# A change to a kernel

A Trainium2 kernel in Tile for eight cores. Each change is traced through the code before it is run; then its result is given, and at the end why.

## The inputs

From the reference program:

~~~python
kernel_name = 'mk_decoder_postln_d1_seqx_r4_3c8a14'
~~~

The reference program's inputs, by name, type and shape, before any split over the cores:

~~~text
x: bfloat16 [16, 128, 256]
ctx_1024: bfloat16 [16, 128, 256]
L0_attn_wq: bfloat16 [16, 256, 16]
L0_attn_bq: bfloat16 [16, 1, 16]
L0_attn_wk: bfloat16 [16, 256, 16]
L0_attn_bk: bfloat16 [16, 1, 16]
L0_attn_wv: bfloat16 [16, 256, 16]
L0_attn_bv: bfloat16 [16, 1, 16]
L0_attn_wo: bfloat16 [256, 256]
L0_attn_bo: bfloat16 [256]
L0_xattn_w: bfloat16 [256]
L0_xattn_u: bfloat16 [256]
L0_ffn_Wg: bfloat16 [8, 256]
L0_ffn_W1: bfloat16 [8, 256, 1024]
L0_ffn_b1: bfloat16 [8, 1024]
L0_ffn_W2: bfloat16 [8, 1024, 256]
L0_ffn_b2: bfloat16 [8, 256]
~~~

## The kernel

This version passes the check below.

~~~python
import math
import concourse.bass as bass
import concourse.tile as tile
from concourse import mybir
F32 = mybir.dt.float32
BF = mybir.dt.bfloat16
ALU = mybir.AluOpType
ACT = mybir.ActivationFunctionType
AX = mybir.AxisListType
P = 128
NB = 2
NE = 8
SPLIT = 3
EPS = 1e-5
def input_shard_spec():
    allc = ("core_a", "core_b", "hbm")
    return {"x": (allc, None, None), "ctx_1024": (allc, None, None)}
def kernel(tc, ins, outs):
    nc = tc.nc
    out = outs[0]
    x, ctx = ins["x"], ins["ctx_1024"]
    wq, wk, wv = ins["L0_attn_wq"], ins["L0_attn_wk"], ins["L0_attn_wv"]
    bq, bk, bv = ins["L0_attn_bq"], ins["L0_attn_bk"], ins["L0_attn_bv"]
    wo, bo = ins["L0_attn_wo"], ins["L0_attn_bo"]
    xw, xu = ins["L0_xattn_w"], ins["L0_xattn_u"]
    Wg, W1, b1, W2, b2 = (ins["L0_ffn_" + k] for k in ("Wg", "W1", "b1", "W2", "b2"))
    with (
        tc.sbuf_pool(name="const", bufs=1) as cp,
        tc.sbuf_pool(name="wts", bufs=1) as wp,
        tc.sbuf_pool(name="work", bufs=1) as sp,
        tc.sbuf_pool(name="gel", bufs=3) as gp,
        tc.psum_pool(name="ps", bufs=1) as pp,
    ):
        def psum(k, shape, dt=F32):
            return pp.tile(shape, dt, name=f"bank{k}", tag=f"bank{k}")
        def sb(shape, dt, name):
            return sp.tile(shape, dt, name=name)
        bqk_row = cp.tile([P, 2, 256], BF, name="bqk_row")
        bvo_row = cp.tile([P, 2, 256], BF, name="bvo_row")
        jt = cp.tile([P, 256], BF, name="jt")
        nhalf = cp.tile([P, 1], F32, name="nhalf")
        e0 = cp.tile([P, P], BF, name="e0")
        ident = cp.tile([P, P], BF, name="ident")
        nident = cp.tile([P, P], BF, name="nident")
        identf = cp.tile([P, P], F32, name="identf")
        for t_, v in ((ident, 1.0), (nident, -1.0), (identf, 1.0)):
            nc.gpsimd.memset(t_[:], 0.0)
            nc.gpsimd.affine_select(out=t_[:], in_=t_[:], compare_op=ALU.not_equal, fill=v,
                                    base=0, pattern=[[-1, P]], channel_multiplier=1)
        x_sb = [sb([P, 256], BF, f"x_sb{b}") for b in range(NB)]
        wq_sb, wk_sb, wv_sb = (sb([P, 16, 2, 16], BF, n) for n in ("wq_sb", "wk_sb", "wv_sb"))
        svB = sb([4, P], BF, "svB")
        ctx_sb = sb([P, NB, 256], BF, "ctx_sb")
        wo_sb = sb([P, 2, 256], BF, "wo_sb")
        w1_sb = [wp.tile([P, 2, 1024], BF, name=f"w1_{e}") for e in range(NE)]
        w2_sb = [wp.tile([P, 8, 256], BF, name=f"w2_{e}") for e in range(NE)]
        wg_sb = sb([NE, 256], BF, "wg_sb")
        b1_sb = sb([64, P], BF, "b1_sb")
        b2_sb = sb([NE, 256], BF, "b2_sb")
        def load_qkv(eng, dst, src):
            eng.dma_start(out=dst[:].rearrange("p h j e -> p h (j e)"), in_=src.rearrange("h (p j) e -> p h (j e)", j=2))
        def setup():
            nc.vector.memset(nhalf[:], -0.5)
            nc.vector.memset(bqk_row[:], 0.0)
            nc.vector.memset(jt[:], 0.0)
            nc.vector.memset(bvo_row[:], 0.0)
            nc.vector.memset(e0[:], 0.0)
            nc.vector.memset(e0[0:1, :], 1.0)
        def loads():
            nc.sync.dma_start(out=x_sb[0][:], in_=x[0])
            load_qkv(nc.scalar, wk_sb, wk)
            nc.sync.dma_start(out=bqk_row[0:1, 1, :], in_=bk.rearrange("h o e -> o (h e)"))
            load_qkv(nc.scalar, wq_sb, wq)
            nc.sync.dma_start(out=bqk_row[0:1, 0, :], in_=bq.rearrange("h o e -> o (h e)"))
            nc.sync.dma_start(out=x_sb[1][:], in_=x[1])
            load_qkv(nc.sync, wv_sb, wv)
            nc.sync.dma_start(out=bvo_row[0:1, 0, :], in_=bv.rearrange("h o e -> o (h e)"))
            nc.sync.dma_start(out=wo_sb[:], in_=wo.rearrange("(c p) i -> p c i", p=P))
            nc.sync.dma_start(out=bvo_row[0:1, 1, :], in_=bo.rearrange("(o d) -> o d", o=1))
            nc.sync.dma_start(out=ctx_sb[:], in_=ctx.rearrange("b t d -> t b d"))
            for e in range(NE):
                nc.sync.dma_start(out=w1_sb[e][:], in_=W1[e].rearrange("(k p) f -> p k f", p=P))
                if e == 0:
                    nc.sync.dma_start(out=b1_sb[:], in_=b1.rearrange("e (f p) -> (e f) p", p=P))
                    nc.sync.dma_start(out=wg_sb[:], in_=Wg[:, :])
                    nc.sync.dma_start(out=b2_sb[:], in_=b2[:, :])
                nc.sync.dma_start(out=w2_sb[e][:], in_=W2[e].rearrange("(f p) d -> p f d", p=P))
        nc.gpsimd.dma_start(out=svB[0:2, :], in_=xw.rearrange("(c p) -> c p", c=2))
        nc.gpsimd.dma_start(out=svB[2:4, :], in_=xu.rearrange("(c p) -> c p", c=2))
        mask = cp.tile([P, 2], F32, name="mask")
        warm = cp.tile([P, 1], F32, name="warm")
        ebase = cp.tile([P, NE], F32, name="ebase")
        nc.gpsimd.memset(ebase[:], math.e)
        v1 = [sb([P, 16, 17], BF, f"v1_{b}") for b in range(NB)]
        for b in range(NB):
            nc.gpsimd.memset(v1[b][:, :, 16:17], 1.0)
        tm1 = cp.tile([P, P], F32, name="tm1")
        nc.gpsimd.iota(tm1[:, 1:P], pattern=[[1, P - 1]], base=0, channel_multiplier=0,
                       allow_small_or_imprecise_dtypes=True)
        nc.gpsimd.memset(tm1[:, 0:1], 0.0)
        As = [sb([P, 2, P], BF, f"As{b}") for b in range(NB)]
        Bs = [sb([P, 2, P], BF, f"Bs{b}") for b in range(NB)]
        st = [sb([P, 9], F32, f"st{i}") for i in range(6)]
        for t_ in As + Bs:
            nc.gpsimd.memset(t_[:, :, 0:2], 0.0)
        for t_ in st:
            nc.gpsimd.memset(t_[:, 6:8], 0.0)
            nc.gpsimd.memset(t_[:, 8:9], 256 * EPS)
        def ln_stats(i, src):
            nc.vector.bn_stats(st[i][:, 0:6], src)
            return ln_aggr(i)
        def ln_aggr(i):
            mv = sb([P, 2], F32, f"mv{i}")
            nc.vector.bn_aggr(mv[:], st[i][:])
            rstd = sb([P, 1], F32, f"rstd{i}")
            nc.gpsimd.tensor_tensor(out=rstd[:], in0=mv[:, 1:2], in1=nhalf[:], op=ALU.pow)
            return mv, rstd
        def ln_apply(ms, src, dst):
            nc.vector.tensor_scalar(out=dst, in0=src, scalar1=ms[0][:, 0:1], scalar2=ms[1][:], op0=ALU.subtract, op1=ALU.mult)
        xT = [sb([P, 2, P], BF, f"xT{b}") for b in range(NB)]
        qT = [sb([P, 2, P], BF, f"qT{b}") for b in range(NB)]
        km = [sb([P, 2, 2, P], BF, f"km{b}") for b in range(NB)]
        m = [sb([P, 16], BF, f"m{b}") for b in range(NB)]
        PT = [sb([P, 4, 4, P], BF, f"PT{b}") for b in range(NB)]
        ps_s, ps_t, ps_o, ps_y, ps_x1, ps_y2, ps_x2 = {}, {}, {}, {}, {}, {}, {}
        x1, x2, lnv = {}, {}, {}
        wq_c = sb([P, 2, 256], BF, "wq_c")
        wk_c = sb([P, 2, 256], BF, "wk_c")
        def junk(n, k, w=256):
            ps = psum(k, [P, 256])
            for _ in range(n):
                nc.tensor.matmul(ps[:, 0:w], lhsT=jt[:, 0:P], rhs=jt[:, 0:w], start=True, stop=True)
        def masks():
            for par in range(2):
                nc.vector.reduce_sum(mask[:, par:par + 1], ident[:].rearrange("p (a b e) -> p b a e", b=2, e=16)[:, par], axis=AX.XY)
        def xpose(b, k):
            ps = psum(k, [P, 2, P], BF)
            for j in range(2):
                nc.tensor.transpose(ps[:, j], x_sb[b][:].rearrange("p (d j) -> p j d", j=2)[:, j], ident[:])
            (nc.scalar.copy if b else nc.vector.tensor_copy)(xT[b][:], ps[:])
        def wcopy(dst, src):
            nc.vector.tensor_copy(dst[:].rearrange("p j (h e) -> p j h e", e=16), src[:].rearrange("p h j e -> p j h e"))
        def proj(b, w_c, i, g, dst):
            gs = slice(g * P, (g + 1) * P)
            for j in range(2):
                nc.tensor.matmul(dst, lhsT=w_c[:, j, gs], rhs=xT[b][:, j], start=(j == 0), stop=False)
            nc.tensor.matmul(dst, lhsT=bqk_row[:, i, gs], rhs=e0[:], start=False, stop=True)
        def proj_q(b, k):
            ps = psum(k, [P, 2, P])
            for g in range(2):
                proj(b, wq_c, 0, g, ps[:, g])
            nc.scalar.copy(qT[b][:], ps[:])
        ps_k = {}
        def proj_k(b, g, k):
            ps_k[b, g] = psum(k, [P, P])
            proj(b, wk_c, 1, g, ps_k[b, g][:])
        def kmask(b, g, act):
            if act:
                for par in range(2):
                    nc.scalar.activation(km[b][:, par, g], ps_k[b, g][:], ACT.Copy, scale=mask[:, par:par + 1])
            else:
                nc.vector.tensor_tensor(out=km[b][:, :, g], in0=ps_k[b, g][:].unsqueeze(1).to_broadcast([P, 2, P]),
                                        in1=mask[:].unsqueeze(2).to_broadcast([P, 2, P]), op=ALU.mult)
        ps_v = {}
        def proj_v(b, k):
            ps_v[b] = psum(k, [P, 16, 16])
            for j in range(2):
                nc.tensor.matmul(ps_v[b][:], lhsT=xT[b][:, j], rhs=wv_sb[:, :, j, :], start=(j == 0), stop=False)
            nc.tensor.matmul(ps_v[b][:], lhsT=e0[:], rhs=bvo_row[:, 0].rearrange("p (h e) -> p h e", e=16), start=False, stop=True)
        def v_copy(b):
            (nc.scalar.copy if b else nc.vector.tensor_copy)(v1[b][:, :, 0:16], ps_v[b][:])
        woT = sb([P, 2, 256], BF, "woT")
        ctxT = sb([P, 2, NB, P], BF, "ctxT")
        ed = sb([P, 2, 2], F32, "ed")
        eu = sb([P, 2], F32, "eu")
        tme = sb([P, 2, P], F32, "tme")
        svT = sb([P, 4], F32, "svT")
        ps_wo = {}
        def out_weights(k):
            ps_wo[0] = psum(k, [P, 2, 256], BF)
            for c in range(2):
                for i in range(2):
                    nc.tensor.transpose(ps_wo[0][:, i, c * P:(c + 1) * P], wo_sb[:, c, i * P:(i + 1) * P], ident[:])
        def wo_copy():
            nc.scalar.copy(woT[:], ps_wo[0][:])
        def scan_weights(k):
            ps_sv = psum(k, [P, 4], BF)
            nc.tensor.transpose(ps_sv[:], svB[:], ident[:4, :4])
            nc.scalar.copy(svT[:], ps_sv[:])
        def scan_exps():
            nc.scalar.activation(eu[:], svT[:, 2:4], ACT.Exp)
            nc.scalar.activation(ed[:, 0], svT[:, 0:2], ACT.Exp, scale=-1.0)
            nc.scalar.activation(ed[:, 1], svT[:, 0:2], ACT.Exp)
            for c in range(2):
                nc.gpsimd.tensor_scalar(out=tme[:, c], in0=tm1[:], scalar1=eu[:, c:c + 1], scalar2=None, op0=ALU.mult)
        def ctx_xpose(k):
            ps_ct = psum(k, [P, 2, NB, P], BF)
            ps_wo[1] = ps_ct
            for c in range(2):
                for b in range(NB):
                    nc.tensor.transpose(ps_ct[:, c, b], ctx_sb[:, b, c * P:(c + 1) * P], ident[:])
        def ctx_copy():
            nc.vector.tensor_copy(ctxT[:], ps_wo[1][:])
        def score(b, r, k):
            rows = slice(32 * r, 32 * r + 32)
            ps_s[b, r] = psum(k, [P, 2, 2, P])
            for g in range(2):
                nc.tensor.matmul(ps_s[b, r][:, g], lhsT=qT[b][rows, g], rhs=km[b][rows, :, g], start=True, stop=True)
        def rowmax(b, r):
            nc.vector.reduce_max(m[b][:, 4 * r:4 * r + 4].rearrange("p (g h) -> p g h", g=2), ps_s[b, r][:], axis=AX.X)
        def score_t(b, r, k):
            rows = slice(32 * r, 32 * r + 32)
            ps_t[b, r] = psum(k, [P, 4, P])
            for i in range(4):
                nc.tensor.matmul(ps_t[b, r][:, i], lhsT=km[b][rows, i % 2, i // 2], rhs=qT[b][rows, i // 2],
                                 start=(i == 0), stop=False, skip_group_check=True)
        def submax(b, r, exp=True):
            for i in range(4):
                nc.tensor.matmul(ps_t[b, r][:, i], lhsT=m[b][:, 4 * r + i:4 * r + i + 1].to_broadcast([P, P]), rhs=nident[:],
                                 start=False, stop=(i == 3), skip_group_check=True)
            if exp:
                softexp(b, r)
        def softexp(b, r):
            nc.scalar.activation(PT[b][:, r], ps_t[b, r][:], ACT.Exp, scale=0.25)
        def pv(b, r, k):
            if r == 0:
                ps_o[b] = psum(k, [P, 16, 17])
            for i in range(4):
                h = 8 * (i // 2) + 2 * r + i % 2
                nc.tensor.matmul(ps_o[b][:, h], lhsT=PT[b][:, r, i], rhs=v1[b][:, h], start=True, stop=True)
        att, attT = {}, {}
        rs = {}
        def recip(b):
            rs[b] = sb([P, 16, 1], F32, f"rs{b}")
            nc.vector.reciprocal(rs[b][:], ps_o[b][:, :, 16:17])
        def normalize(b):
            att[b] = sb([P, 16, 16], BF, f"att{b}")
            nc.vector.tensor_tensor(out=att[b][:], in0=ps_o[b][:, :, 0:16], in1=rs[b][:].to_broadcast([P, 16, 16]), op=ALU.mult)
        def y_init(b, k):
            ps_y[b] = psum(k, [P, 256])
            nc.tensor.matmul(ps_y[b][:], lhsT=ident[:], rhs=x_sb[b][:], start=True, stop=False)
            nc.tensor.matmul(ps_y[b][:], lhsT=e0[:], rhs=bvo_row[:, 1], start=False, stop=False)
        def att_xpose(b, k):
            ps_at = psum(k, [P, 2, P], BF)
            for c in range(2):
                nc.tensor.transpose(ps_at[:, c], att[b][:].rearrange("p h e -> p (h e)")[:, c * P:(c + 1) * P], ident[:])
            attT[b] = sb([P, 2, P], BF, f"attT{b}")
            nc.scalar.copy(attT[b][:], ps_at[:])
        def y_proj(b):
            for c in range(2):
                nc.tensor.matmul(ps_y[b][:], lhsT=attT[b][:, c], rhs=woT[:, c], start=False, stop=(c == 1))
        def ln1_stats(b):
            lnv[b] = ln_stats(b, ps_y[b][:])
        def ln1(b):
            x1[b] = sb([P, 256], F32, f"x1_{b}")
            ln_apply(lnv[b], ps_y[b][:], x1[b][:])
        def x1_xpose(b, k):
            ps_x1[b] = psum(k, [P, 2, P])
            for c in range(2):
                nc.tensor.transpose(ps_x1[b][:, c], x1[b][:, c * P:(c + 1) * P], identf[:])
        EK, ENK, x1T, KV, T1, Y = ([sb([P, 2, P], BF, f"{n}{b}") for b in range(NB)] for n in ("EK", "ENK", "x1T", "KV", "T1_", "Y"))
        def exps(b):
            for c in range(2):
                nc.scalar.activation(ENK[b][:, c], ps_x1[b][:, c], ACT.Exp, scale=-1.0, bias=svT[:, 2 + c:3 + c])
            nc.scalar.activation(EK[b][:], ps_x1[b][:], ACT.Exp)
            nc.gpsimd.tensor_tensor(out=T1[b][:], in0=EK[b][:], in1=tme[:], op=ALU.mult)
        def x1_copy(b):
            (nc.vector.tensor_copy if b else nc.scalar.copy)(x1T[b][:], ps_x1[b][:])
        def scan(b, dst, i, src, c):
            nc.vector.tensor_tensor_scan(out=dst[b][:, c, 2:P], data0=ed[:, i, c:c + 1].to_broadcast([P, P - 2]),
                                         data1=src[b][:, c, 1:P - 1], initial=0.0, op0=ALU.mult, op1=ALU.add)
        def scan_b(b, cs=(0, 1)):
            for c in cs:
                scan(b, Bs, 1, ENK, c)
        def kv(b):
            nc.vector.tensor_tensor(out=KV[b][:], in0=EK[b][:], in1=ctxT[:, :, b], op=ALU.mult)
        def kvb(b):
            nc.vector.tensor_tensor(out=Y[b][:], in0=KV[b][:], in1=Bs[b][:], op=ALU.mult)
        def scan_a(b, cs=(0, 1)):
            for c in cs:
                scan(b, As, 0, KV, c)
        def y2_part(b, t_, k=None, last=False):
            if k is not None:
                ps_y2[b] = psum(k, [P, 2, P])
            for c in range(2):
                nc.tensor.matmul(ps_y2[b][:, c], lhsT=t_[b][:, c], rhs=ident[:], start=(k is not None and c == 0),
                                 stop=(last and c == 1), skip_group_check=True)
        def ln2_bn(b):
            nc.vector.bn_stats(st[2 + b][:, 0:6], ps_y2[b][:].rearrange("p c d -> p (c d)"))
        def ln2_aggr(b):
            lnv[b] = ln_aggr(2 + b)
        def ln2_stats(b):
            lnv[b] = ln_stats(2 + b, ps_y2[b][:].rearrange("p c d -> p (c d)"))
        def ln2(b):
            x2[b] = sb([P, 256], BF, f"x2_{b}")
            ln_apply(lnv[b], ps_y2[b][:].rearrange("p c d -> p (c d)"), x2[b][:])
        x2T = [sb([P, 2, P], BF, f"x2T{b}") for b in range(NB)]
        x2TT = sb([P, 2, NB, P], BF, "x2TT")
        def x2_xpose(b, k):
            ps = psum(k, [P, 2, P], BF)
            for c in range(2):
                nc.tensor.transpose(ps[:, c], x2[b][:, c * P:(c + 1) * P], ident[:])
            nc.vector.tensor_copy(x2TT[:, :, b], ps[:])
        wgT = sb([P, 2, NE], BF, "wgT")
        b1T = sb([P, 64], F32, "b1T")
        def ffn_weights(k):
            ps = psum(k, [P, 80], BF)
            for c in range(2):
                nc.tensor.transpose(ps[:, c * NE:(c + 1) * NE], wg_sb[:, c * P:(c + 1) * P], ident[:NE, :NE])
            nc.tensor.transpose(ps[:, 16:80], b1_sb[:], ident[:64, :64])
            nc.scalar.copy(wgT[:], ps[:, 0:16].rearrange("p (c e) -> p c e", c=2))
            nc.scalar.copy(b1T[:], ps[:, 16:80])
        G, acc, ge, GT = {}, {}, {}, {}
        def gate1(b, k):
            ps_lg = psum(k, [P, NE])
            for c in range(2):
                nc.tensor.matmul(ps_lg[:], lhsT=x2TT[:, c, b], rhs=wgT[:, c], start=(c == 0), stop=(c == 1))
            mx = sb([P, 1], F32, f"mx{b}")
            nc.vector.reduce_max(mx[:], ps_lg[:], axis=AX.X)
            lg = sb([P, NE], F32, f"lg{b}")
            nc.vector.tensor_scalar(out=lg[:], in0=ps_lg[:], scalar1=mx[:], scalar2=None, op0=ALU.subtract)
            ge[b] = sb([P, NE], F32, f"ge{b}")
            nc.gpsimd.tensor_tensor(out=ge[b][:], in0=ebase[:], in1=lg[:], op=ALU.pow)
        def gate2(b):
            gs = sb([P, 1], F32, f"gs{b}")
            nc.vector.reduce_sum(gs[:], ge[b][:], axis=AX.X)
            nc.vector.reciprocal(gs[:], gs[:])
            G[b] = sb([P, NE], F32, f"G{b}")
            nc.vector.tensor_scalar(out=G[b][:], in0=ge[b][:], scalar1=gs[:], scalar2=None, op0=ALU.mult)
        def gate3(b, k):
            ps_gt = psum(k, [NE, P])
            nc.tensor.transpose(ps_gt[:], G[b][:], identf[:])
            GT[b] = sb([NE, P], BF, f"GT{b}")
            nc.vector.tensor_copy(GT[b][:], ps_gt[:])
        def gate4(b, k):
            ps_b = psum(k, [P, 256])
            nc.tensor.matmul(ps_b[:], lhsT=GT[b][:], rhs=b2_sb[:], start=True, stop=True)
            nc.vector.tensor_tensor(out=acc[b][:], in0=ps_b[:], in1=acc[b][:], op=ALU.add)
        gel, ps_e = {}, {}
        segs = [(e, (0,)) for e in range(SPLIT)] + [(e, (0, 1)) for e in range(SPLIT, NE)] + [(e, (1,)) for e in range(SPLIT)]
        units = [(s, u) for s in range(len(segs)) for u in range(2 * len(segs[s][1]))]
        def fts(s):
            return 4 // len(segs[s][1])
        def up(i):
            s, u = units[i]
            e, bs = segs[s]
            n, w = len(bs), fts(s)
            if u == 0:
                gel[s] = gp.tile([P, 8, n, P], BF, name="gel", tag="gel")
            ps_h = psum(i % 3, [P, w, n, P])
            rhs = x2TT[:] if n == 2 else x2TT[:, :, bs[0]:bs[0] + 1]
            for f in range(w):
                ft = w * u + f
                for k in range(2):
                    nc.tensor.matmul(ps_h[:, f], lhsT=w1_sb[e][:, k, ft * P:(ft + 1) * P], rhs=rhs[:, k], start=(k == 0), stop=(k == 1))
            for f in range(w):
                ft = w * u + f
                nc.scalar.activation(gel[s][:, ft], ps_h[:, f], ACT.Gelu_apprx_tanh, bias=b1T[:, e * 8 + ft:e * 8 + ft + 1])
        def down(i):
            s, u = units[i]
            e, bs = segs[s]
            w = fts(s)
            for j, b in enumerate(bs):
                if u == 0:
                    ps_e[b] = psum(3 + 2 * b + s % 2, [P, 256])
                for ft in range(w * u, w * u + w):
                    nc.tensor.matmul(ps_e[b][:], lhsT=gel[s][:, ft, j], rhs=w2_sb[e][:, ft], start=(ft == 0), stop=(ft == 7))
            if w * u + w == 8:
                for b in bs:
                    prev = acc.get(b, x2[b])
                    if b not in acc:
                        acc[b] = sb([P, 256], F32, f"acc{b}")
                    nc.vector.scalar_tensor_tensor(out=acc[b][:], in0=ps_e[b][:], scalar=G[b][:, e:e + 1], in1=prev[:], op0=ALU.mult, op1=ALU.add)
        def finish(b, halves):
            mine = sb([P, 256], BF, f"mine{b}")
            if halves == 1:
                ms = ln_stats(4 + b, acc[b][:])
            else:
                nc.scalar.activation(warm[:], nhalf[:], ACT.Abs_reciprocal_sqrt)
                nc.vector.bn_stats(st[4 + b][:, 0:6], acc[b][:])
                ms = (sb([P, 2], F32, f"mv{4 + b}"), sb([P, 1], F32, f"rstd{4 + b}"))
                nc.vector.bn_aggr(ms[0][:], st[4 + b][:])
                nc.scalar.activation(ms[1][:], ms[0][:, 1:2], ACT.Abs_reciprocal_sqrt)
            ln_apply(ms, acc[b][:], mine[:])
            n = P // halves
            every = [sb([P, 8, 256], BF, f"every{b}_{h}") for h in range(halves)]
            for h in range(halves):
                rows = slice(h * n, (h + 1) * n)
                with tc.collective(replica_groups=[list(range(8))], shared_outs=[every[h][rows]], sems=1, stream=b + h) as cc:
                    (recv,) = cc.sems
                    cc.remote_dma_broadcast_einops(every[h][rows], mine[rows], remote_sem=recv, repeat="R p f -> S p R f")
                    cc.wait_inc(recv, 16, acquire=[every[h][rows]])
            for h in range(halves):
                rows = slice(h * n, (h + 1) * n)
                nc.sync.dma_start(out=out.rearrange("(r b) t d -> b t r d", b=NB)[b, rows], in_=every[h][rows])
        ET = mybir.EngineType
        with tc.manual_schedule(engines={ET.PE, ET.Activation, ET.DVE, ET.SP}):
            setup()
            loads()
            nc.scalar.activation(warm[:], nhalf[:], ACT.Exp)
            junk(7, 6)
            masks()
            xpose(0, 2)
            junk(5, 6)
            wcopy(wk_c, wk_sb)
            proj_k(0, 0, 1)
            proj_k(0, 1, 3)
            wcopy(wq_c, wq_sb)
            proj_q(0, 0)
            kmask(0, 0, False)
            kmask(0, 1, False)
            xpose(1, 2)
            proj_v(0, 7)
            v_copy(0)
            scan_weights(4)
            scan_exps()
            for r in range(4):
                score(0, r, r)
            for r in (0, 2, 1):
                score_t(0, r, 4 + r)
            rowmax(0, 0)
            out_weights(7)
            wo_copy()
            submax(0, 0)
            score_t(0, 3, 0)
            rowmax(0, 1)
            submax(0, 1)
            proj_q(1, 7)
            rowmax(0, 2)
            submax(0, 2)
            proj_k(1, 0, 1)
            proj_k(1, 1, 2)
            rowmax(0, 3)
            submax(0, 3)
            kmask(1, 0, False)
            kmask(1, 1, False)
            pv(0, 0, 4)
            pv(0, 1, 4)
            score(1, 0, 7)
            score(1, 1, 1)
            score(1, 2, 2)
            score(1, 3, 3)
            score_t(1, 0, 5)
            score_t(1, 1, 6)
            score_t(1, 2, 0)
            rowmax(1, 0)
            pv(0, 2, 4)
            pv(0, 3, 4)
            recip(0)
            normalize(0)
            submax(1, 0)
            rowmax(1, 1)
            att_xpose(0, 4)
            score_t(1, 3, 7)
            y_init(0, 5)
            y_proj(0)
            submax(1, 1)
            rowmax(1, 2)
            submax(1, 2)
            ln1_stats(0)
            proj_v(1, 4)
            v_copy(1)
            ctx_xpose(1)
            rowmax(1, 3)
            submax(1, 3)
            junk(3, 4)
            ln1(0)
            ctx_copy()
            x1_xpose(0, 2)
            exps(0)
            for r in range(4):
                pv(1, r, 3)
            y_init(1, 6)
            junk(4, 5)
            recip(1)
            normalize(1)
            att_xpose(1, 1)
            scan_b(0)
            x1_copy(0)
            junk(3, 5)
            y_proj(1)
            kv(0)
            kvb(0)
            y2_part(0, x1T, 0)
            y2_part(0, T1)
            y2_part(0, Y)
            ffn_weights(1)
            scan_a(0, (0,))
            ln1_stats(1)
            scan_a(0, (1,))
            junk(3, 5)
            y2_part(0, As, last=True)
            ln2_bn(0)
            ln2_aggr(0)
            ln1(1)
            junk(5, 5)
            x1_xpose(1, 7)
            exps(1)
            nc.scalar.activation(warm[:], nhalf[:], ACT.Gelu_apprx_tanh)
            junk(3, 5)
            ln2(0)
            x2_xpose(0, 3)
            gate1(0, 4)
            scan_b(1)
            kv(1)
            kvb(1)
            x1_copy(1)
            scan_a(1)
            extra = {
                3: [lambda: y2_part(1, x1T, 5), lambda: y2_part(1, T1), lambda: y2_part(1, Y), lambda: y2_part(1, As, last=True),
                    lambda: ln2_stats(1), lambda: gate2(0), lambda: ln2(1)],
                5: [lambda: gate3(0, 6), lambda: x2_xpose(1, 7)],
                6: [lambda: gate4(0, 6), lambda: gate1(1, 7)],
                8: [lambda: gate2(1)],
                9: [lambda: gate3(1, 7)],
                12: [lambda: gate4(1, 7)],
            }
            n = len(units)
            lag = 2
            done0 = 2 * SPLIT + 4 * (NE - SPLIT)
            for i in range(n + lag):
                if i < n:
                    up(i)
                for f in extra.get(i, []):
                    f()
                if i >= lag:
                    down(i - lag)
                    if i - lag == done0 - 1:
                        finish(0, 1)
            finish(1, 2)
~~~

## The check

Each version is built for the chip and then run in the instruction-level simulator with its race detector on. The run must end, and the outputs must be finite and agree with the reference within bounds. A version can fail by a data race, a semaphore race, a deadlock, NaN or inf, wrong values, a read of memory that it has not written, or a refusal by the build. The simulator fills memory that was never written with NaN and refuses most reads of bytes that still belong to an earlier tile. Tile gives a tile its slot at its first write; tiles of one tag take their slots in the order in which the code first writes them, while other ready work may be reordered; a deadlock over slots is found when the kernel is built.

## Change 1, to the kernel above

~~~diff
--- before.py
+++ after.py
@@ -10,7 +10,7 @@
 P = 128
 NB = 2
 NE = 8
-SPLIT = 3
+SPLIT = 4
 EPS = 1e-5
 def input_shard_spec():
     allc = ("core_a", "core_b", "hbm")
@@ -513,7 +513,7 @@
                 6: [lambda: gate4(0, 6), lambda: gate1(1, 7)],
                 8: [lambda: gate2(1)],
                 9: [lambda: gate3(1, 7)],
-                12: [lambda: gate4(1, 7)],
+                20: [lambda: gate4(1, 7)],
             }
             n = len(units)
             lag = 2
~~~

### Trace

1. Hunks in order.
 - `SPLIT = 3` to `4`: alters `segs`, `units`, `done0`, the `gel` shapes per segment, the parity `s % 2` behind the `ps_e` banks, and the trip at which `finish(0, 1)` is called.
 - The `extra` key `12` becomes `20`: moves `gate4(1, 7)`, which touches bank 7, `GT[1]`, `b2_sb` and `acc[1]`.

2. Lists by hand. `segs`: s=0..3 are experts 0..3 with `(0,)`, s=4..7 are experts 4..7 with `(0, 1)`, s=8..11 are experts 0..3 with `(1,)`. Units: 4·2 = 8 (i=0..7), 4·4 = 16 (i=8..23), 4·2 = 8 (i=24..31). So n=32, as before (6+20+6), and the loop runs i=0..33. Each batch sees all eight experts once.

3. Does `finish(0, 1)` see a complete `acc[0]`? `done0 = 8 + 16 = 24`, so it follows `down(23)` at i=25. Unit 23 is s=7, u=3, w=2, where `w * u + w == 8` holds and the last batch 0 update has just been written. Segments 8..11 hold only batch 1. The count agrees.

4. Does `x2TT[:, :, 1]` exist before the first two-batch `up`? `x2_xpose(1, 7)` is in `extra[5]`; the first n=2 unit is now i=8 (formerly 6). Units 0..7 read only `x2TT[:, :, 0:1]`, written before the loop. The margin has grown.

5. Do `G[1]` and `x2[1]` exist at the first batch 1 update? Segment 4 ends with unit 11, whose `down` runs at i=13. `gate2(1)` is at i=8 and `ln2(1)` at i=3. `prev` is `x2[1]`, and `acc[1]` is created at i=13. For batch 0, `down(1)` at i=3 follows `gate2(0)` in the same trip.

6. Is `acc[1]` there for `gate4(1, 7)`? Key 12 would have come before i=13 and found no entry. At i=20 the dict has it, with two updates done (units 11 and 15, at i=13 and i=17). `nc.vector.tensor_tensor(out=acc[b][:], in0=ps_b[:], in1=acc[b][:], op=ALU.add)` adds in place on DVE; unit 19 updates next at i=21. Tile orders these through the tile's accesses, and addition does not care where the bias enters. Key 20 is below 34, so the call happens exactly once.

7. Bank 7: `ps_gt` from i=9 is read by the copy into `GT[1]`; then `ps_b` is first written at i=20. `up` uses banks 0..2, `ps_e` 3..6, so nothing else claims 7 between. The add has one PSUM input and one SBUF input, within the Trainium skill's PSUM page limit of one PSUM tensor input on VectorE.

8. Banks 5 and 6 under the new parity. `ps_e[1]` starts at s=4 in bank 5 at i=10 (formerly s=3, bank 6). Bank 5 held `ps_y2[1]`, last read by `ln2(1)` at i=3. Bank 6 is first taken by s=5, unit 12, at i=14, after `gate4(0, 6)` at i=6. Batch 1 then alternates through s=11 in bank 6; batch 0 runs 3, 4, ... ending s=7 in bank 4. Consecutive segments never share a bank.

9. Could the three `gel` slots deadlock? s=3 opens at unit 6 and needs s=0, units 0..1, whose last `down` was at i=3. s=4 opens at unit 8 and needs s=1, finished by `down(3)` at i=5. s=8 opens at unit 24 and needs s=5, units 12..15, finished at i=17. s=11 opens at 30 and needs s=8, finished at i=27. Each release precedes the claim on PE's order.

10. Shapes: w=4, n=1 and w=2, n=2 both give 512 fp32, one 2 KiB bank. The slot size is still set by n=2, so SBUF does not grow; `b1T` stops at column 63.

11. Could the moved `gate4` stall a cycle at i=20? Its PE matmul needs `GT[1]` and bank 7, both settled by i=9; DVE waits on that matmul; PE waits on nothing later on DVE. `up(20)` uses bank 2, released by unit 17's Gelu. No loop forms.

12. Weighing: the riskiest new access is `acc[1]` in the moved `gate4`, closed by `acc[b] = sb(...)` at i=13, seven trips earlier. No fault stands; the forecast is a pass.

Verdict before the run: it passes the check (chance of passing: 95 in 100).

### Result

The version passed the check.

## Why change 1 passed

A near version read memory that it had not written, or went out of bounds:

~~~text
concourse.bass_interp.WorkerFailure: Worker process crashed during simulation: 1 (exit code 1), 2 (exit code 1), 3 (exit code 1), 4 (exit code 1), 5 (exit code 1), 6 (exit code 1), 7 (exit code 1), 8 (exit code 1)
Worker 1 raised RuntimeError: Attempt to read data for sbuf tensor x2TT_227 (id: 87) accessed memory that's partially uninitialized
(The other workers' errors are in this exception's `raised`, and on stderr.)
~~~

From that version to this one:

~~~diff
--- before.py
+++ after.py
@@ -11,5 +11,5 @@
 NB = 2
 NE = 8
-SPLIT = 2
+SPLIT = 4
 EPS = 1e-5
 def input_shard_spec():
@@ -514,5 +514,5 @@
                 8: [lambda: gate2(1)],
                 9: [lambda: gate3(1, 7)],
-                12: [lambda: gate4(1, 7)],
+                20: [lambda: gate4(1, 7)],
             }
             n = len(units)
~~~

The easiest place to break is the first segment with both batches. There `up` takes `rhs = x2TT[:] if n == 2 else x2TT[:, :, bs[0]:bs[0] + 1]`, so both halves of `x2TT` must be written. The batch 1 half is written by `x2_xpose(1, 7)` under `extra` key 5, which runs after `up(5)`.

With `SPLIT = 4` the single-batch segments take units 0 to 7, and the first two-batch `up` is at i=8, three trips later. With 3 it was i=6. With the near version's 2 it is i=4: `up(4)` reads all of `x2TT` before `x2_xpose(1, 7)` is issued, and PE's order here is the written one under `tc.manual_schedule`. That matches its message that `x2TT_227` is "partially uninitialized". The rule comes from the code's order and the message.

The other half of the change keeps `gate4(1, 7)` sound. `acc[1]` is created by `acc[b] = sb([P, 256], F32, f"acc{b}")` when unit 11 is retired at i=13. Key 12 would look up a missing entry (not run); key 20 finds it, after the updates at i=13 and i=17.

The trace in hindsight. The forecast was right. Step 4 decided it: units 0 to 7 read only batch 0, and the first n=2 unit, i=8, comes after the write at key 5. The near version fails at that very read. Step 6 closed the second risk, with `acc[1]` created at i=13 before key 20. The recounts of `done0` as 24, of the `ps_e` banks, and of the `gel` claims at units 6, 8, 24 and 30 hold. The pass settles for the checker the doubts about `gel` slots and bank 7; it settles nothing about the chip.

To carry over. When a constant moves the boundary between one-batch and two-batch units, recompute the trip of the first full `x2TT` read and of each dictionary entry's creation, and compare them with the fixed trip keys of the work that writes or uses them.
